# A change to a kernel

A Trainium2 kernel in raw Bass. Each change is traced through the code before it is run; then its result is given, and at the end why.

## The inputs

From the reference program:

~~~python
kernel_name = 'mk_gnn_resnorm_d4_gnn_r32_a871b1'
~~~

The reference program's inputs, by name, type and shape:

~~~text
x: float32 [50000, 96]
src: int32 [50000]
dst: int32 [50000]
edge_attr_32: float32 [50000, 32]
edge_attr_4: float32 [50000, 4]
L0_gnn_W0: float32 [2, 96, 96]
L0_gnn_b0: float32 [2, 96]
L0_gnn_W1: float32 [2, 96, 96]
L0_gnn_b1: float32 [2, 96]
L0_gnn_W2: float32 [2, 192, 96]
L0_gnn_b2: float32 [2, 96]
L1_gnn_qW: float32 [96, 96]
L1_gnn_kW: float32 [96, 96]
L1_gnn_vW: float32 [96, 96]
L2_gnn_W_node: float32 [96, 96]
L2_gnn_b_node: float32 [96]
L2_gnn_g_node: float32 [96]
L2_gnn_beta_node: float32 [96]
L2_gnn_W_edge: float32 [4, 96]
L2_gnn_b_edge: float32 [96]
L2_gnn_g_edge: float32 [96]
L2_gnn_beta_edge: float32 [96]
L2_gnn_W_msg: float32 [288, 96]
L2_gnn_b_msg: float32 [96]
L2_gnn_g_msg: float32 [96]
L2_gnn_beta_msg: float32 [96]
L3_gnn_We: float32 [32, 96]
L3_gnn_be: float32 [96]
L3_gnn_W1: float32 [96, 96]
L3_gnn_b1: float32 [96]
L3_gnn_W2: float32 [96, 96]
L3_gnn_b2: float32 [96]
L3_gnn_gamma: float32 [96]
L3_gnn_beta: float32 [96]
~~~

## The kernel

This version passes the check below. Parts that the changes do not touch are left out, as marked.

~~~python
import concourse.bass as bass
from concourse import mybir
from contextlib import ExitStack
F32 = mybir.dt.float32
I32 = mybir.dt.int32
ALU = mybir.AluOpType
ACT = mybir.ActivationFunctionType
AX = mybir.AxisListType
N = 50000
D = 96
W = D + 1
HEADS = 4
DH = D // HEADS
M = D + HEADS
P = 128
TILES = N // P
TAIL = N - TILES * P
GT = 3
GR = 10
LAPS = TILES // (GT * GR)
GROUPS = LAPS * GR
RING = 5
PAIRS = GROUPS // 2
STEP = 8
SLOTS = TILES + 2
DUMP = N
HALF_TABLE = SLOTS * 5 // 8
# ... lines 28 to 30 left out
class Phase(ExitStack):
    count = 0
    def __init__(self, nc):
        super().__init__()
        self.nc = nc
        Phase.count += 1
        self.tag = f"p{Phase.count}_"
        self.sems = []
    def sbuf(self, name, shape, dt):
        return self.enter_context(self.nc.sbuf_tensor(self.tag + name, shape, dt))
    def psum(self, name, shape, dt):
        return self.enter_context(self.nc.psum_tensor(self.tag + name, shape, dt))
    def semaphore(self, name):
# ... lines 44 to 51 left out
class Count:
    def __init__(self, ctx, nc, name, unit=1):
        self.sem = ctx.semaphore(name)
        self.unit = unit
        nc.sync.sem_inc(self.sem, START * unit)
    def done(self, g):
        return (g + (START + 1)) * self.unit
    def free(self, g, ring):
        return (g + (START + 1 - ring)) * self.unit
class DmaRing:
    def __init__(self, ctx, nc, name, dmas=1, pool=False, ring=RING):
        self.ring = ring
        self.sems = [ctx.semaphore(f"{name}{s}") for s in range(ring)]
        self.inc = 16 * dmas
        self.first = 1 if pool else 2
        if not pool:
            for s in self.sems:
                nc.sync.sem_inc(s, self.inc)
    def sem(self, k):
        return self.sems[k % self.ring]
    def done(self, i, k):
        return (i * (GR // self.ring) + (k // self.ring + self.first)) * self.inc
    def free(self, i, k):
        return (i * (GR // self.ring) + (k // self.ring + 1)) * self.inc
def wait_apart(eng, steady, *waits):
    held = [v if isinstance(v, int) else eng.snap(eng.to_reg(v)) for _, v in waits]
    eng.wait_ge(steady, 1)
    for (sem, _), value in zip(waits, held):
        eng.wait_ge(sem, value)
def laps(eng, stages):
    most = max(max(leads) if isinstance(leads, tuple) else leads for leads, _ in stages)
    def group(g):
        return (g // GR, g % GR, *(LAST if g == GROUPS else FULL)) if 0 <= g <= GROUPS else None
    def beside(g):
        for leads, step in stages:
            if isinstance(leads, tuple):
                groups = [group(g + lead) for lead in leads]
                if any(groups):
                    step(*groups)
            elif group(g + leads):
                step(*group(g + leads))
    for g in range(-most, 0):
        beside(g)
    with eng.Fori(0, LAPS - 1) as i:
        for k in range(GR):
            for leads, step in stages:
                if isinstance(leads, tuple):
                    step(*((i + (k + lead) // GR, (k + lead) % GR, *FULL) for lead in leads))
                else:
                    step(i + (k + leads) // GR, (k + leads) % GR, *FULL)
    for g in range(GROUPS - GR, GROUPS + 1):
        beside(g)
def group_rows(dram, g, T, rows):
    if rows == TAIL:
        return dram[TILES * P:N, :].rearrange("(t p) f -> p t f", t=1)
    return dram[bass.ds(g * (GT * P), GT * P), :].rearrange("(t p) f -> p t f", p=P)
def group_cols(dram, g, rows):
    if rows == TAIL:
        return dram[:, TILES * P:N]
    return dram[:, bass.ds(g * (GT * P), GT * P)]
class Chip:
    pass
def gnn(nc, given, out):
    with ExitStack() as ctx:
        def sb(name, shape, dt=F32):
            return ctx.enter_context(nc.sbuf_tensor(name, shape, dt))
        def dram(name, shape, dt=F32):
            return nc.dram_tensor(name, shape, dt, kind="Internal").ap()
        c = Chip()
        c.iota256 = sb("iota256", [P, 2 * P])
        c.tile_base = sb("tile_base", [P, SLOTS])
# ... lines 123 to 129 stand in the diff
        c.w_dst = sb("w_dst", [D, D])
        c.w_feat = sb("w_feat", [D, D])
        c.w_edge4 = sb("w_edge4", [5, D])
        c.w_node = sb("w_node", [D, D])
        c.w_edge32 = sb("w_edge32", [33, D])
# ... lines 135 to 139 left out
        c.hop_tab = dram("steps_dram", [(PAIRS + 1), 2 * STEP], I32)
        c.att = [dram(f"att{h}", [P * SLOTS, M]) for h in range(2)]
        x1, x2, x3, x4 = (dram(f"x{l}", [N, D]) for l in range(1, 5))
        x0 = given["x"]
        c.src, c.src_cols, c.dst, c.dst_cols = (given[k] for k in ("src", "src_cols", "dst", "dst_cols"))
        with ExitStack() as early:
# ... lines 146 to 153 left out
            with nc.sbuf_tensor("node_tab", [P, SLOTS, W], F32) as c.node_tab:
                load_and_index(nc, c, given)
                edge_norm(nc, c, given)
                gather_sum(nc, c, x0, clear=c.att)
# ... lines 158 to 162 left out
        with nc.sbuf_tensor("node_tab2", [P, SLOTS, W], F32) as c.node_tab:
# ... lines 164 to 173 left out
def load_and_index(nc, c, given):
    with Phase(nc) as ctx:
        def sb(name, shape, dt=F32):
            return ctx.sbuf(name, shape, dt)
        def sem(name):
            return ctx.semaphore(name)
# ... lines 180 to 186 left out
        step_rows = sb("step_rows", [PAIRS + 1, 2, STEP], I32)
# ... lines 188 to 191 left out
        mix = ctx.psum("mix", [P, 4, 512], F32)
# ... lines 193 to 209 left out
        tail = slice(TILES * P, N)
        src, dst = given["src"], given["dst"]
        @block.sync
        def _(sp):
            sp.wait_ge(filled, 4)
            loads = [(hops[0:PAIRS, :], dst[0:TILES * P].rearrange("(i f) -> i f", i=PAIRS)),
                     (hops[PAIRS:PAIRS + 1, 0:P], dst[N - P:N].rearrange("(o f) -> o f", o=1)),
# ... lines 217 to 227 left out
            sp.dma_start(c.steps[:], c.hop_tab.rearrange("(o i) k -> o (i k)", o=1)).then_inc(steps_in, 16)
            sp.wait_ge(steps_in, 16)
        @block.gpsimd
        def _(pool):
            nc.gpsimd.iota(c.iota256[:], pattern=[[1, 2 * P]], base=0, channel_multiplier=0,
                           allow_small_or_imprecise_dtypes=True)
            nc.gpsimd.iota(c.tile_base[:], pattern=[[P, SLOTS]], base=0, channel_multiplier=0,
# ... lines 235 to 244 left out
            nc.gpsimd.memset(flat(c.node_tab[:, HALF_TABLE:SLOTS, :]), 0.0)
# ... lines 246 to 260 left out
        def _(dve):
# ... lines 262 to 265 left out
            nc.vector.memset(c.zeros[:], 0.0)
# ... lines 267 to 292 left out
            nc.vector.memset(flat(c.node_tab[:, 0:HALF_TABLE, :]), 0.0)
class Norm:
    def __init__(self, ctx, nc, name):
        self.nc = nc
        self.mv = ctx.sbuf(f"{name}_mv", [D, 2], F32)
        self.inv = ctx.sbuf(f"{name}_inv", [D, 1], F32)
        self.root = ctx.sbuf(f"{name}_root", [D, 1], F32)
        self.stepped = ctx.semaphore(f"{name}_stepped")
        self.rooted = ctx.semaphore(f"{name}_rooted")
# ... lines 302 to 318 left out
def flat(ap):
    return ap.rearrange("p a b -> p (a b)")
def record(stat, g):
    return flat(stat[:, bass.ds(g, 1), :])
def edge_norm(nc, c, given):
    with Phase(nc) as ctx:
        def sb(name, shape, dt=F32):
            return ctx.sbuf(name, shape, dt)
        def sem(name):
            return ctx.semaphore(name)
# ... lines 329 to 332 left out
        h_ps = ctx.psum("h_ps", [P, 2, 512], F32)
        fold_ps = ctx.psum("fold_ps", [P, 512], F32)
        norm = Norm(ctx, nc, "edge")
        feats_in = DmaRing(ctx, nc, "feats_in")
# ... lines 337 to 339 left out
        ones_set = sem("ones_set")
# ... lines 341 to 344 left out
        def _(sp):
            def load(i, k, T, rows):
                g = i * GR + k
                wait_apart(nc.sync, ones_set, (multiplied.sem, multiplied.free(g, RING)))
                sp.dma_start(feats[0:4, k % RING, 0:T * rows], group_cols(given["edge4_t"], g, rows))\
                    .then_inc(feats_in.sem(k), 16)
            sp.wait_ge(ones_set, 1)
# ... lines 352 to 375 left out
        def _(dve):
            nc.vector.memset(feats[:], 1.0).then_inc(ones_set, 1)
# ... lines 378 to 390 left out
def clear_table(nc, c):
    with Phase(nc) as ctx:
        block = ctx.enter_context(nc.Block())
        @block.vector
        def _(dve):
            nc.vector.memset(flat(c.node_tab[:, 0:HALF_TABLE, :]), 0.0)
        @block.gpsimd
        def _(pool):
            nc.gpsimd.memset(flat(c.node_tab[:, HALF_TABLE:SLOTS, :]), 0.0)
class NodeSum:
    def __init__(self, ctx, nc, c):
        self.nc, self.c, self.tag = nc, c, ctx.tag
# ... lines 403 to 424 stand in the diff
                nc.tensor.reg_load(more, c.steps[0:1, bass.ds(g * STEP + 4, 4)])
                for j in range(T):
                    count = nc.tensor.snap(more[j], min_val=0, max_val=TILES)
                    with nc.tensor.If(count > 0):
                        with nc.tensor.Fori(0, count):
# ... lines 430 to 447 stand in the diff
        far = nc.vector.alloc_register(self.tag + "far_steps_dve")
        near = [[nc.vector.alloc_register(self.tag + f"near_dve{s}_{j}") for j in range(4)] for s in range(2)]
        more = [nc.vector.alloc_register(self.tag + f"more_dve{j}") for j in range(4)]
        nc.vector.reg_mov(far, 0)
        first = {}
        def match(g, j, rows, base):
            t = g * GT + j
            dve.wait_ge(self.summed.sem, self.summed.free(t, GT))
            nc.vector.tensor_scalar(self.hot[0:rows, j, :], c.iota256[0:rows, :], c.tile_base[0:rows, bass.ds(base, 1)],
                                    c.dst_f[0:rows, bass.ds(t, 1)], ALU.add, ALU.is_equal).then_inc(self.hot_made.sem, 1)
        def add(g, k, j):
            t = g * GT + j
# ... lines 460 to 466 stand in the diff
            nc.vector.reg_load(near[k % 2], c.steps[0:1, bass.ds(g * STEP, 4)])
            match(g, 0, rows, nc.vector.snap(near[k % 2][0], min_val=0, max_val=TILES))
        def middle(i, k, T, rows):
            g = i * GR + k
            regs = near[k % 2]
            for j in range(T):
                first[j] = nc.vector.snap(regs[j], min_val=0, max_val=TILES)
            with nc.vector.If(nc.vector.snap(regs[3], min_val=0, max_val=TILES) > 0):
                nc.vector.reg_load(more, c.steps[0:1, bass.ds(g * STEP + 4, 4)])
                for j in range(T):
                    count = nc.vector.snap(more[j], min_val=0, max_val=TILES)
                    with nc.vector.If(count > 0):
                        with nc.vector.Fori(0, count) as n:
# ... lines 480 to 483 left out
                            dve.wait_ge(self.added.sem, self.added.free(g * GT, 1))
                            nc.vector.tensor_scalar(self.far_hot[0:rows, :], c.iota256[0:rows, 0:P],
                                                    c.tile_base[0:rows, bass.ds(tile, 1)],
                                                    c.dst_f[0:rows, bass.ds(t, 1)], ALU.add, ALU.is_equal)\
# ... lines 488 to 494 stand in the diff
                match(g, j, rows, first[j])
                add(g, k, j - 1)
        def end(i, k, T, rows):
            add(i * GR + k, k, T - 1)
        return start, middle, end
def gather_sum(nc, c, x, edge32_t=None, clear=()):
    with Phase(nc) as ctx:
        def sb(name, shape, dt=F32):
            return ctx.sbuf(name, shape, dt)
        def sem(name):
            return ctx.semaphore(name)
        rows_in = sb("rows_in", [P, RING, GT, W])
        idx = sb("idx", [P, GR, GT], I32)
        idx_in = DmaRing(ctx, nc, "idx_in", ring=GR)
        gathered = DmaRing(ctx, nc, "gathered", GT, pool=True)
        ones_set = sem("ones_set")
        node_sum = NodeSum(ctx, nc, c)
        if edge32_t is not None:
            feats = sb("feats", [33, RING, GT * P])
            msg = sb("msg", [P, 2, GT, W])
            pre_ps = ctx.psum("pre_ps", [P, 2, 512], F32)
            feats_in = DmaRing(ctx, nc, "feats_in")
            pre_made = Count(ctx, nc, "pre_made")
            msg_made = Count(ctx, nc, "msg_made")
        block = ctx.enter_context(nc.Block())
        @block.sync
        def _(sp):
            def load(i, k, T, rows):
                g = i * GR + k
                if edge32_t is not None:
                    wait_apart(nc.sync, ones_set, (pre_made.sem, pre_made.free(g, GR)))
                else:
                    wait_apart(nc.sync, ones_set, (node_sum.summed.sem,
                                                   node_sum.summed.free(g * GT + GT - 1, GT * GR)))
                sp.dma_start(idx[0:rows, k % GR, 0:T], idx_cols(c.src_cols, c.src, g, rows))\
                    .then_inc(idx_in.sem(k), 16)
            def load_feats(i, k, T, rows):
                g = i * GR + k
                wait_apart(nc.sync, ones_set, (pre_made.sem, pre_made.free(g, RING)))
                sp.dma_start(feats[0:32, k % RING, 0:T * rows], group_cols(edge32_t, g, rows))\
                    .then_inc(feats_in.sem(k), 16)
            sp.wait_ge(ones_set, 1)
            laps(nc.sync, [(0, load)] if edge32_t is None else [(3, load), (0, load_feats)])
        @block.gpsimd
        def _(pool):
            used = pre_made if edge32_t is not None else node_sum.summed
# ... lines 541 to 544 left out
            def gather(i, k, T, rows):
                take.next_group(k, [used_at])
                idx_value, used_value = take.value(idx_at), take.value(used_at)
                pool.wait_ge(ones_set, 1)
# ... lines 549 to 555 left out
        def _(pe):
            pe.wait_ge(ones_set, 1)
            def pre(i, k, T, rows):
# ... lines 559 to 562 left out
                for j in range(T):
                    to = pre_ps[0:rows, k % 2, j * D:(j + 1) * D]
                    nc.tensor.matmul(to, feats[:, k % RING, j * P:j * P + rows], c.w_edge32[:], start=True, stop=False)
                    last = nc.tensor.matmul(to, c.ident[0:rows, 0:rows], rows_in[0:rows, k % RING, j, 0:D],
                                            start=False, stop=True)
                last.then_inc(pre_made.sem, 1)
            if edge32_t is not None:
                add_up = node_sum.on_tensor(pe, lambda k, j, rows: msg[0:rows, k % 2, j, :],
                                            lambda i, k: pe.wait_ge(msg_made.sem, msg_made.done(i * GR + k)))
            else:
                add_up = node_sum.on_tensor(pe, lambda k, j, rows: rows_in[0:rows, k % RING, j, :],
# ... lines 574 to 588 stand in the diff
                def rectify(i, k, T, rows):
                    g = i * GR + k
                    act.wait_ge(pre_made.sem, pre_made.done(g))
                    act.wait_ge(node_sum.summed.sem, node_sum.summed.free(g * GT + GT - 1, 2 * GT))
                    nc.scalar.activation(msg[0:rows, k % 2, 0:T, 0:D],
# ... lines 594 to 597 left out
        def _(dve):
# ... lines 599 to 601 left out
            nc.vector.memset(rows_in[:, :, :, D:W], 1.0).then_inc(ones_set, 1)
            start, middle, end = node_sum.on_vector(dve)
            laps(nc.vector, [(0, middle), (1, start), (0, end)])
def idx_cols(cols, whole, g, rows):
    if rows == TAIL:
        return whole[TILES * P:N].rearrange("(p o) -> p o", o=1)
    return cols[:, bass.ds(g * GT, GT)]
def gather_tile(nc, to, table, idx):
    return nc.gpsimd.indirect_dma_start(out=to, out_offset=None, in_=table,
                                        in_offset=bass.IndirectOffsetOnAxis(ap=idx, axis=0))
class PoolTakes:
    def __init__(self, nc, tag):
        self.nc, self.tag = nc, tag
        self.rings = []
        self.made = 0
# ... lines 617 to 627 left out
    def value(self, at):
        return self.nc.gpsimd.snap(at[0])
class RowNorm:
    def __init__(self, ctx, nc, c, name, steady, factor=None):
        def sb(what, shape):
            return ctx.sbuf(f"{name}_{what}", shape, F32)
        self.nc, self.c, self.factor, self.steady = nc, c, factor, steady
        self.stat = sb("stat", [P, 2, GT, 6])
        self.mv = sb("mv", [P, 2, GT, 2])
        self.dev = sb("dev", [P, 2, GT])
        self.root = sb("root", [P, 2, GT])
        self.bias = sb("bias", [P, 2, GT])
        self.stat_made = Count(ctx, nc, f"{name}_stat_made")
        self.mv_made = Count(ctx, nc, f"{name}_mv_made")
        self.dev_made = Count(ctx, nc, f"{name}_dev_made")
        self.root_made = Count(ctx, nc, f"{name}_root_made")
        self.bias_made = Count(ctx, nc, f"{name}_bias_made")
    def records(self, g, b, T, rows, tile):
        for j in range(T):
            last = self.nc.vector.bn_stats(self.stat[0:rows, b, j, :], tile(j))
        last.then_inc(self.stat_made.sem, 1)
    def moments(self, g, b, T, rows):
        wait_apart(self.nc.vector, self.steady, (self.stat_made.sem, self.stat_made.done(g)))
        for j in range(T):
            last = self.nc.vector.bn_aggr(self.mv[0:rows, b, j, :], self.stat[0:rows, b, j, :])
        last.then_inc(self.mv_made.sem, 1)
# ... lines 654 to 668 left out
    def apply(self, act, g, b, T, rows, tile, to):
# ... lines 670 to 674 left out
        for j in range(T):
            bias = self.bias[0:rows, b, j:j + 1] if biased else 0.0
            last = self.nc.scalar.activation(to(j), tile(j), ACT.Identity if biased else ACT.Copy, bias=bias,
                                             scale=self.root[0:rows, b, j:j + 1])
        return last
def measure_rows(*parts):
    for norm, g, b, T, rows, tile in parts:
        norm.records(g, b, T, rows, tile)
    for norm, g, b, T, rows, _ in parts:
        norm.moments(g, b, T, rows)
def finish_rows(dve, *parts):
    for norm, g, b, T, rows in parts:
        norm.invert(dve, g, b, T, rows)
    for norm, g, b, T, rows in parts:
        norm.make_bias(dve, g, b, T, rows)
def take_sums(nc, c, steady, taken, used, sums, g, k, T):
    wait_apart(nc.gpsimd, steady, (used.sem, used.free(g, 2)))
    tiles = GT if T == GT else 2
# ... lines 693 to 699 stand in the diff
    return last
def mix_nodes(nc, c, x, x_out, layer, first):
    with Phase(nc) as ctx:
        def sb(name, shape, dt=F32):
            return ctx.sbuf(name, shape, dt)
# ... lines 705 to 709 left out
        x_t_ps = ctx.psum("x_t_ps", [P, 2, 512], F32)
        s_t_ps = ctx.psum("s_t_ps", [P, 2, 512], F32)
        y_ps = ctx.psum("y_ps", [P, 2, 512], F32)
        ones_set = ctx.semaphore("ones_set")
        loaded = DmaRing(ctx, nc, "loaded")
        stored = DmaRing(ctx, nc, "stored")
# ... lines 716 to 722 left out
        spread = RowNorm(ctx, nc, c, "spread", ones_set, factor=D / (D - 1))
        if first is not None:
            first_in = sb("first_in", [P, RING, GT, D])
            z = sb("z", [P, 2, GT, D])
            first_loaded = DmaRing(ctx, nc, "first_loaded")
            z_made = Count(ctx, nc, "z_made")
            norm = RowNorm(ctx, nc, c, "norm", ones_set)
        block = ctx.enter_context(nc.Block())
        @block.sync
        def _(sp):
            def load(i, k, T, rows):
                g = i * GR + k
                wait_apart(nc.sync, ones_set, (x_turned.sem, x_turned.free(g, RING)))
                sp.dma_start(x_in[0:rows, k % RING, 0:T, 0:D], group_rows(x, g, T, rows)).then_inc(loaded.sem(k), 16)
                if first is not None:
                    wait_apart(nc.sync, ones_set, (z_made.sem, z_made.free(g, RING)))
                    sp.dma_start(first_in[0:rows, k % RING, 0:T, :], group_rows(first, g, T, rows))\
                        .then_inc(first_loaded.sem(k), 16)
            sp.wait_ge(ones_set, 1)
# ... lines 742 to 744 left out
        def _(pool):
            def take(i, k, T, rows):
                take_sums(nc, c, ones_set, taken, s_turned, sums, i * GR + k, k, T)
            laps(nc.gpsimd, [(0, take)])
        @block.tensor
        def _(pe):
# ... lines 751 to 760 left out
            def mix(i, k, T, rows):
# ... lines 762 to 766 left out
                for j in range(T):
                    to = y_ps[0:rows, k % 2, j * D:(j + 1) * D]
                    nc.tensor.matmul(to, x_t[:, k % 2, j * P:j * P + rows], c.mix_self[layer][:], start=True, stop=False)
                    last = nc.tensor.matmul(to, s_t[:, k % 2, j * P:j * P + rows], c.mix_near[layer][:],
                                            start=False, stop=True)
                last.then_inc(mixed.sem, 1)
            pe.wait_ge(ones_set, 1)
            laps(nc.tensor, [(1, turn), (0, mix)])
        @block.scalar
        def _(act):
# ... lines 777 to 792 left out
            def store(i, k, T, rows):
                g = i * GR + k
                act.wait_ge(res_made.sem, res_made.done(g))
                nc.scalar.dma_start(group_rows(x_out, g, T, rows), res[0:rows, k % RING, 0:T, :])\
# ... lines 797 to 806 left out
        def _(dve):
# ... lines 808 to 823 left out
            def join(i, k, T, rows):
# ... lines 825 to 828 left out
                for j in range(T):
                    last = nc.vector.scalar_tensor_tensor(z[0:rows, k % 2, j, :], y_ps[0:rows, k % 2, j * D:(j + 1) * D],
                                                          spread.root[0:rows, k % 2, j:j + 1],
                                                          first_in[0:rows, k % RING, j, :], ALU.mult, ALU.add)
                last.then_inc(z_made.sem, 1)
# ... lines 834 to 843 left out
            nc.vector.memset(x_in[:, :, :, D:W], 1.0).then_inc(ones_set, 1)
# ... lines 845 to 848 left out
def attention_edges(nc, c, x):
    with Phase(nc) as ctx:
        def sb(name, shape, dt=F32):
            return ctx.sbuf(name, shape, dt)
        def ps(name):
            return ctx.psum(name, [P, 512], F32)
# ... lines 855 to 864 left out
        pay = sb("pay", [P, 2, GT, M])
        same = sb("same", [P, RING, GT, P])
        before = sb("before", [P, GT, P])
# ... lines 868 to 870 left out
        total = sb("total", [P, RING, GT, M])
# ... lines 872 to 874 left out
        idx_in = DmaRing(ctx, nc, "idx_in", 2, ring=GR)
        sources_in = DmaRing(ctx, nc, "sources_in")
        gathered = DmaRing(ctx, nc, "gathered", 2 * GT, pool=True)
# ... lines 878 to 898 left out
        def _(sp):
# ... lines 900 to 906 left out
            def load_sources(i, k, T, rows):
# ... lines 908 to 910 left out
                row = (c.src[TILES * P:N] if rows == TAIL else c.src[bass.ds(g * (GT * P), GT * P)])
                sp.dma_start(sources[0:rows, k % RING, 0:n], row.rearrange("(o f) -> o f", o=1).to_broadcast([rows, n]))\
# ... lines 913 to 916 left out
        def _(pool):
# ... lines 918 to 921 left out
            added = [nc.gpsimd.alloc_register(f"added{h}") for h in range(2)]
            nc.gpsimd.iota(dump_rows[:], pattern=[[0, 1]], base=DUMP, channel_multiplier=1).then_inc(dump_set, 1)
            pool.wait_ge(dump_set, 1)
            for h in range(2):
                nc.gpsimd.indirect_dma_start(
                    out=c.att[h], out_offset=bass.IndirectOffsetOnAxis(ap=dump_rows[:], axis=0),
                    in_=flat(c.zeros[:])[:, 0:M], in_offset=None, compute_op=ALU.add).then_inc(scattered[h], 16)
                nc.gpsimd.reg_mov(added[h], 16)
# ... lines 930 to 933 left out
            def scatter(j, k, T, rows, total_value):
                h = (GT * k + j) % 2
                added_value = nc.gpsimd.snap(added[h])
# ... lines 937 to 941 left out
                nc.gpsimd.indirect_dma_start(
                    out=c.att[h], out_offset=bass.IndirectOffsetOnAxis(ap=target[0:rows, k % RING, j:j + 1], axis=0),
                    in_=total[0:rows, k % RING, j, :], in_offset=None, compute_op=ALU.add).then_inc(scattered[h], 16)
                nc.gpsimd.reg_add(added[h], added[h], 16)
            def move(of_gather, of_scatter):
# ... lines 947 to 956 left out
                    take.next_group(1, [total_at])
                    total_value = take.value(total_at)
                for j in range(GT):
                    if of_scatter and j < of_scatter[2]:
                        scatter(j, *of_scatter[1:], total_value)
# ... lines 962 to 968 stand in the diff
        def _(pe):
            def turn(i, k, T, rows):
                g = i * GR + k
                pe.wait_ge(gathered.sem(k), gathered.done(i, k))
                pe.wait_ge(s_copied.sem, s_copied.free(g, 1))
# ... lines 974 to 977 left out
            def project(i, k, T, rows):
# ... lines 979 to 982 left out
                for j in range(T):
                    for n, (to, side) in enumerate(((q_ps, s_t), (k_ps, d_t), (v_ps, d_t))):
                        last = nc.tensor.matmul(to[0:rows, j * D:(j + 1) * D], side[:, k % 2, j * P:j * P + rows],
                                                c.qkv[:, n * D:(n + 1) * D], start=True, stop=True)
                last.then_inc(projected.sem, 1)
            def sum_up(i, k, T, rows):
# ... lines 989 to 991 left out
                for j in range(T):
                    last = nc.tensor.matmul(total_ps[0:rows, j * M:(j + 1) * M], same[0:rows, k % RING, j, 0:rows],
                                            pay[0:rows, k % 2, j, :], start=True, stop=True)
                last.then_inc(totalled.sem, 1)
# ... lines 996 to 998 left out
        def _(act):
# ... lines 1000 to 1005 left out
            def copy_q(i, k, T, rows):
# ... lines 1007 to 1009 left out
                nc.scalar.copy(flat(q[0:rows, 0:T, :]), q_ps[0:rows, 0:T * D]).then_inc(q_copied.sem, 1)
# ... lines 1011 to 1016 left out
            def copy_total(i, k, T, rows):
# ... lines 1018 to 1021 left out
                nc.scalar.copy(flat(total[0:rows, k % RING, 0:T, :]), total_ps[0:rows, 0:T * M]).then_inc(total_copied.sem, 1)
            laps(nc.scalar, [(2, copy_s), (1, copy_q), (1, weigh), (0, copy_total)])
        @block.vector
        def _(dve):
            def match(i, k, T, rows):
# ... lines 1027 to 1029 left out
                for j in range(T):
                    last = nc.vector.tensor_scalar(same[0:rows, k % RING, j, 0:rows],
                                                   sources[0:rows, k % RING, j * P:j * P + rows],
                                                   c.src_f[0:rows, bass.ds(g * GT + j, 1)], None, ALU.is_equal)
                last.then_inc(matched.sem, 1)
                dve.wait_ge(matched.sem, matched.done(g))
                dve.wait_ge(total_copied.sem, total_copied.free(g, RING))
                for j in range(T):
                    last = nc.vector.scalar_tensor_tensor(before[0:rows, j, 0:rows], same[0:rows, k % RING, j, 0:rows], 1.0,
                                                          c.lower[0:rows, 0:rows], ALU.mult, ALU.mult,
                                                          accum_out=repeats[0:rows, k % RING, j:j + 1])
                last.then_inc(counted.sem, 1)
                dve.wait_ge(counted.sem, counted.done(g))
                nc.vector.scalar_tensor_tensor(target_f[0:rows, k % RING, 0:T], repeats[0:rows, k % RING, 0:T], 0.0,
                                               c.to_dump[0:rows, bass.ds(g * GT, T)], ALU.is_gt, ALU.mult)\
# ... lines 1045 to 1047 left out
                nc.vector.tensor_tensor(target[0:rows, k % RING, 0:T], target_f[0:rows, k % RING, 0:T],
                                        c.src_f[0:rows, bass.ds(g * GT, T)], ALU.add).then_inc(aimed.sem, 1)
# ... lines 1050 to 1055 left out
            def score_edges(i, k, T, rows):
# ... lines 1057 to 1059 left out
                nc.vector.tensor_tensor(flat(qk[0:rows, 0:T, :]), flat(q[0:rows, 0:T, :]), k_ps[0:rows, 0:T * D],
# ... lines 1061 to 1063 left out
                nc.vector.tensor_reduce(score[0:rows, 0:T * HEADS],
                                        flat(qk[0:rows, 0:T, :]).rearrange("p (h f) -> p h f", f=DH), AX.X, ALU.add)\
# ... lines 1066 to 1069 left out
            def pay_edges(i, k, T, rows):
# ... lines 1071 to 1074 left out
                nc.vector.tensor_copy(pay[0:rows, k % 2, 0:T, D:M], w.rearrange("p (t h) -> p t h", h=HEADS))
                for j in range(T):
                    last = nc.vector.tensor_tensor(
                        pay[0:rows, k % 2, j, 0:D].rearrange("p (h f) -> p h f", f=DH),
                        v_ps[0:rows, j * D:(j + 1) * D].rearrange("p (h f) -> p h f", f=DH),
                        w[:, j * HEADS:(j + 1) * HEADS].rearrange("p (h o) -> p h o", o=1).to_broadcast([rows, HEADS, DH]),
                        ALU.mult)
                last.then_inc(paid.sem, 1)
            nc.vector.memset(before[:], 0.0).then_inc(ready, 1)
            laps(nc.vector, [(2, match), (2, copy_d), (1, score_edges), (1, pay_edges)])
def attention_nodes(nc, c, x, x_out):
    with Phase(nc) as ctx:
        def sb(name, shape, dt=F32):
            return ctx.sbuf(name, shape, dt)
        att_in = sb("att_in", [P, RING, GT, M])
        att_in2 = sb("att_in2", [P, RING, GT, M])
# ... lines 1091 to 1097 left out
        x_t_ps = ctx.psum("x_t_ps", [P, 2, 512], F32)
        f_ps = ctx.psum("f_ps", [P, 2, 512], F32)
        ready = ctx.semaphore("ready")
        loaded = DmaRing(ctx, nc, "loaded", 3)
        att_whole = Count(ctx, nc, "att_whole")
        stored = DmaRing(ctx, nc, "stored")
# ... lines 1104 to 1116 left out
        def _(sp):
            def load(i, k, T, rows):
                g = i * GR + k
                wait_apart(nc.sync, ready, (z_made.sem, z_made.free(g, RING)))
                for h, to in enumerate((att_in, att_in2)):
                    sp.dma_start(to[0:rows, k % RING, 0:T, :], group_rows(c.att[h], g, T, rows)).then_inc(loaded.sem(k), 16)
                sp.dma_start(x_in[0:rows, k % RING, 0:T, :], group_rows(x, g, T, rows)).then_inc(loaded.sem(k), 16)
# ... lines 1124 to 1142 left out
        def _(act):
# ... lines 1144 to 1160 left out
            def store(i, k, T, rows):
                g = i * GR + k
                act.wait_ge(res_made.sem, res_made.done(g))
                nc.scalar.dma_start(group_rows(x_out, g, T, rows), res[0:rows, k % RING, 0:T, :])\
# ... lines 1165 to 1169 left out
        def _(pool):
            def see(i, k, T, rows):
# ... lines 1172 to 1174 left out
                for j in range(T):
                    last = nc.gpsimd.tensor_tensor(
                        seen[0:rows, k % 2, j, :].rearrange("p (h f) -> p h f", f=DH),
                        att_in[0:rows, k % RING, j, 0:D].rearrange("p (h f) -> p h f", f=DH),
                        share[0:rows, k % 2, j, :].rearrange("p (h o) -> p h o", o=1).to_broadcast([rows, HEADS, DH]),
                        ALU.mult)
                last.then_inc(seen_made.sem, 1)
            laps(nc.gpsimd, [(0, see)])
        @block.vector
        def _(dve):
            nc.vector.memset(share[:], 0.0).then_inc(ready, 1)
            def add_up(i, k, T, rows):
                g = i * GR + k
                dve.wait_ge(loaded.sem(k), loaded.done(i, k))
                whole = flat(att_in[0:rows, k % RING, 0:T, :])
                nc.vector.tensor_tensor(whole, whole, flat(att_in2[0:rows, k % RING, 0:T, :]), ALU.add)\
                    .then_inc(att_whole.sem, 1)
            def divide(i, k, T, rows):
# ... lines 1193 to 1195 left out
                at = share[0:rows, k % 2, 0:T, :]
                nc.vector.tensor_scalar(at, att_in[0:rows, k % RING, 0:T, D:M], 1e-8, None, ALU.add)\
                    .then_inc(floored.sem, 1)
                dve.wait_ge(floored.sem, floored.done(g))
                nc.vector.reciprocal(at, at).then_inc(shared.sem, 1)
            def join(i, k, T, rows):
# ... lines 1202 to 1204 left out
                nc.vector.scalar_tensor_tensor(flat(z[0:rows, k % 2, 0:T, :]), flat(x_in[0:rows, k % RING, 0:T, :]), 2.0,
                                               flat(seen[0:rows, k % 2, 0:T, :]), ALU.mult, ALU.add)\
# ... lines 1207 to 1216 left out
def message_edges(nc, c, x, edge4_t):
    with Phase(nc) as ctx:
        def sb(name, shape, dt=F32):
            return ctx.sbuf(name, shape, dt)
# ... lines 1221 to 1229 left out
        s_t_ps, d_t_ps, f_t_ps, m_t_ps, msg_ps = (ctx.psum(n, [P, 512], F32)
                                                  for n in ("s_t_ps", "d_t_ps", "f_t_ps", "m_t_ps", "msg_ps"))
        ready = ctx.semaphore("ready")
        idx_in = DmaRing(ctx, nc, "idx_in", 2, ring=GR)
        feats_in = DmaRing(ctx, nc, "feats_in")
        gathered = DmaRing(ctx, nc, "gathered", 2 * GT, pool=True)
        turned = Count(ctx, nc, "turned")
        s_copied = Count(ctx, nc, "s_copied")
        d_copied = Count(ctx, nc, "d_copied")
        f_made = Count(ctx, nc, "f_made")
        multiplied = Count(ctx, nc, "multiplied")
        m_made = Count(ctx, nc, "m_made")
        counted = Count(ctx, nc, "counted")
        turned_back = Count(ctx, nc, "turned_back")
        msg_made = Count(ctx, nc, "msg_made")
        node_sum = NodeSum(ctx, nc, c)
        block = ctx.enter_context(nc.Block())
        @block.sync
        def _(sp):
            def load(i, k, T, rows):
                g = i * GR + k
                wait_apart(nc.sync, ready, (turned.sem, turned.free(g, GR)))
                sp.dma_start(idx[0:rows, k % GR, 0, 0:T], idx_cols(c.src_cols, c.src, g, rows))\
# ... lines 1253 to 1278 left out
        def _(pe):
# ... lines 1280 to 1302 left out
            def turn_back(i, k, T, rows):
# ... lines 1304 to 1306 left out
                for j in range(T):
                    last = nc.tensor.transpose(msg_ps[0:rows, j * D:(j + 1) * D], m_t[:, k % 2, j * P:j * P + rows],
                                               c.ident[0:D, 0:D])
                last.then_inc(turned_back.sem, 1)
            add_up = node_sum.on_tensor(pe, lambda k, j, rows: msg[0:rows, k % 2, j, :],
# ... lines 1312 to 1315 left out
        def _(act):
# ... lines 1317 to 1328 left out
            def copy_back(i, k, T, rows):
                g = i * GR + k
                act.wait_ge(turned_back.sem, turned_back.done(g))
                act.wait_ge(node_sum.summed.sem, node_sum.summed.free(g * GT + GT - 1, 2 * GT))
# ... lines 1333 to 1336 left out
        def _(dve):
# ... lines 1338 to 1349 left out
            start, middle, end = node_sum.on_vector(dve)
            laps(nc.vector, [(3, copy_d), (2, count), (0, middle), (1, start), (0, end)])
def message_nodes(nc, c, x, x_out):
    with Phase(nc) as ctx:
        def sb(name, shape, dt=F32):
            return ctx.sbuf(name, shape, dt)
# ... lines 1356 to 1368 left out
        x_t_ps = ctx.psum("x_t_ps", [P, 2, 512], F32)
        s_t_ps = ctx.psum("s_t_ps", [P, 2, 512], F32)
        f_t_ps = ctx.psum("f_t_ps", [P, 512], F32)
        z_ps = ctx.psum("z_ps", [P, 2, 512], F32)
        small_ps = ctx.psum("small_ps", [P, 512], F32)
# ... lines 1374 to 1379 left out
        loaded = DmaRing(ctx, nc, "loaded")
        stored = DmaRing(ctx, nc, "stored")
# ... lines 1382 to 1393 left out
        def _(sp):
            def load(i, k, T, rows):
                g = i * GR + k
                wait_apart(nc.sync, ready, (x_turned.sem, x_turned.free(g, RING)))
                sp.dma_start(x_in[0:rows, k % RING, 0:T, 0:D], group_rows(x, g, T, rows)).then_inc(loaded.sem(k), 16)
# ... lines 1399 to 1407 left out
        def _(pe):
# ... lines 1409 to 1430 left out
            def join(i, k, T, rows):
# ... lines 1432 to 1435 left out
                for j in range(T):
                    to = z_ps[0:rows, k % 2, j * D:(j + 1) * D]
                    at = slice(j * P, j * P + rows)
                    nc.tensor.matmul(to, x_t[:, k % 2, at], keep_x[:], start=True, stop=False)
                    nc.tensor.matmul(to, s_t[:, k % 2, at], scale_m[:], start=False, stop=False)
                    last = nc.tensor.matmul(to, f_t[:, k % 2, at], scale_n[:], start=False, stop=True)
                last.then_inc(joined.sem, 1)
            laps(nc.tensor, [(3, turn), (2, project), (1, join)])
        @block.scalar
        def _(act):
# ... lines 1446 to 1463 left out
            def store(i, k, T, rows):
                g = i * GR + k
                act.wait_ge(res_made.sem, res_made.done(g))
                nc.scalar.dma_start(group_rows(x_out, g, T, rows), res[0:rows, k % RING, 0:T, :])\
# ... lines 1468 to 1498 left out
def mlp_nodes(nc, c, x):
    with Phase(nc) as ctx:
        def sb(name, shape, dt=F32):
            return ctx.sbuf(name, shape, dt)
# ... lines 1503 to 1506 left out
        h_t_ps = ctx.psum("h_t_ps", [P, 2, 512], F32)
# ... lines 1508 to 1523 left out
        def _(sp):
            def load(i, k, T, rows):
                g = i * GR + k
                wait_apart(nc.sync, ready, (h_made.sem, h_made.free(g, RING)))
                sp.dma_start(x_in[0:rows, k % RING, 0:T, :], group_rows(x, g, T, rows)).then_inc(loaded.sem(k), 16)
# ... lines 1529 to 1531 left out
        def _(pool):
            def join(i, k, T, rows):
                g = i * GR + k
                wait_apart(nc.gpsimd, ready, (loaded.sem(k), loaded.done(i, k)), (turned.sem, turned.free(g, 2)))
                nc.gpsimd.tensor_tensor(h[0:rows, k % 2, 0:T, :], x_in[0:rows, k % RING, 0:T, :],
                                        c.node_tab[0:rows, bass.ds(g * GT, T), 0:D], ALU.add).then_inc(h_made.sem, 1)
            laps(nc.gpsimd, [(0, join)])
        @block.tensor
        def _(pe):
# ... lines 1541 to 1552 left out
            def two(i, k, T, rows):
# ... lines 1554 to 1559 left out
                for j in range(T):
                    last = nc.tensor.matmul(h2_ps[0:rows, k % 2, j * D:(j + 1) * D], r_t[:, k % 2, j * P:j * P + rows],
                                            c.w2[:], start=True, stop=True)
                last.then_inc(second.sem, 1)
# ... lines 1564 to 1594 left out
def out_nodes(nc, c, x, out):
    with Phase(nc) as ctx:
        def sb(name, shape, dt=F32):
            return ctx.sbuf(name, shape, dt)
# ... lines 1599 to 1620 left out
        def _(sp):
            def load(i, k, T, rows):
                g = i * GR + k
                wait_apart(nc.sync, ready, (z_made.sem, z_made.free(g, RING)))
                sp.dma_start(x_in[0:rows, k % RING, 0:T, :], group_rows(x, g, T, rows)).then_inc(loaded.sem(k), 16)
# ... lines 1626 to 1629 left out
        def _(pe):
            pe.wait_ge(diag_made, 2)
            for n in range(2):
                last = nc.tensor.matmul(rows_ps[:, n * D:(n + 1) * D], c.ones[0:D, :], diag[:, n, :], start=True, stop=True)
            last.then_inc(spread_out, 1)
# ... lines 1635 to 1660 left out
        def _(dve):
# ... lines 1662 to 1666 left out
            for n, to in enumerate((scale, shift)):
                for j in range(GT):
                    last = nc.vector.tensor_copy(to[:, j, :], rows_ps[:, n * D:(n + 1) * D])
            last.then_inc(ready, 1)
            def add_shift(i, k, T, rows):
# ... lines 1672 to 1674 left out
                nc.vector.tensor_tensor(u, u, flat(shift[0:rows, 0:T, :]), ALU.add).then_inc(shifted.sem, 1)
# ... lines 1676 to 1689 left out
def wait_stores(sp, stored):
    for k in range(RING):
        last = max(g for g in range(GROUPS + 1) if g % RING == k)
        sp.wait_ge(stored.sem(k), stored.done(last // GR, last % GR))
# ... lines 1694 to 1735 left out
~~~

## The check

Each version is built for the chip and then run in the instruction-level simulator with its race detector on. The run must end, and the outputs must be finite and agree with the reference within bounds. A version can fail by a data race, a semaphore race, a deadlock, NaN or inf, wrong values, a read of memory that it has not written, or a refusal by the build. The simulator fills memory that was never written with NaN and refuses most reads of bytes that still belong to an earlier tile. The race detector takes semaphore waits and drains, with what follows from them, as order. Queue order serves between TensorE's matmuls and transposes, except in the row-tile case below; on another engine it does not order a compute instruction's write after an earlier compute instruction's read, whatever the distance. It also counts as data races, when nothing orders them, two engines on one PSUM bank and 32-partition quadrant, reads included; two matmuls from different row tiles of one tiling mode into one bank and quadrant; and two Pool instructions in which different Q7 cores both read or both write the same 16 partitions, the cores being counted from each operand's start partition. A wait on an engine's compute instruction covers its earlier compute instructions. Most reads of SBUF or PSUM bytes last written under another tensor's name are refused, padding included.

## Change 1, to the kernel above

~~~diff
--- before.py
+++ after.py
@@ -123,7 +123,7 @@
         c.ident = sb("ident", [P, P])
         c.ones = sb("ones", [P, P])
         c.eps = sb("eps", [P, 1])
-        c.zeros = sb("zeros", [P, GT, W])
+        c.zeros = sb("zeros", [P, GT, M])
         c.dst_f = sb("dst_f", [P, TILES + 1])
         c.steps = sb("steps", [1, (GROUPS + 2) * STEP], I32)
         c.w_src = sb("w_src", [W, D])
@@ -403,22 +403,26 @@
         self.hot = ctx.sbuf("hot", [P, GT, 2 * P], F32)
         self.far_hot = ctx.sbuf("far_hot", [P, P], F32)
         self.acc = ctx.psum("acc", [P, 2, 512], F32)
-        self.far_acc = ctx.psum("far_acc", [P, 512], F32)
         self.hot_made = Count(ctx, nc, "hot_made")
         self.summed = Count(ctx, nc, "summed")
         self.added = Count(ctx, nc, "added")
         self.far_matched = ctx.semaphore("far_matched")
         self.far_summed = ctx.semaphore("far_summed")
         self.far_added = ctx.semaphore("far_added")
+    def acc_of(self, j):
+        at = j % 2 * 2 * W
+        return self.acc[:, j // 2, at:at + 2 * W]
     def on_tensor(self, pe, rows_of, wait_rows):
         nc, c = self.nc, self.c
         far = nc.tensor.alloc_register(self.tag + "far_steps_pe")
         any_far = nc.tensor.alloc_register(self.tag + "any_far_pe")
         more = [nc.tensor.alloc_register(self.tag + f"more_pe{j}") for j in range(4)]
         nc.tensor.reg_mov(far, 0)
+        def load_flag(g):
+            nc.tensor.reg_load(any_far, c.steps[0:1, bass.ds(g * STEP + 3, 1)])
+        load_flag(0)
         def step(i, k, T, rows):
             g = i * GR + k
-            nc.tensor.reg_load(any_far, c.steps[0:1, bass.ds(g * STEP + 3, 1)])
             some = nc.tensor.snap(any_far, min_val=0, max_val=TILES)
             wait_rows(i, k)
             with nc.tensor.If(some > 0):
@@ -430,18 +434,20 @@
                             nc.tensor.reg_add(far, far, 1)
                             now = nc.tensor.snap(far)
                             pe.wait_ge(self.far_matched, now)
-                            nc.tensor.matmul(self.far_acc[:, 0:W], self.far_hot[0:rows, :], rows_of(k, j, rows),
+                            nc.tensor.matmul(self.acc[:, 1, 2 * W:3 * W], self.far_hot[0:rows, :], rows_of(k, j, rows),
                                              start=True, stop=True).then_inc(self.far_summed, 1)
                             pe.wait_ge(self.far_added, now)
             for j in range(T):
                 t = g * GT + j
                 pe.wait_ge(self.hot_made.sem, self.hot_made.done(t))
-                pe.wait_ge(self.added.sem, self.added.free(t, 2))
+                pe.wait_ge(self.added.sem, self.added.free(t, GT))
                 for h in range(2):
-                    last = nc.tensor.matmul(self.acc[:, (GT * k + j) % 2, h * W:(h + 1) * W],
+                    last = nc.tensor.matmul(self.acc_of(j)[:, h * W:(h + 1) * W],
                                             self.hot[0:rows, j, h * P:(h + 1) * P], rows_of(k, j, rows),
                                             start=True, stop=True)
                 last.then_inc(self.summed.sem, 1)
+                if j == 1:
+                    load_flag(g + 1)
         return step
     def on_vector(self, dve):
         nc, c = self.nc, self.c
@@ -460,7 +466,7 @@
             dve.wait_ge(self.added.sem, self.added.free(t, 1))
             dve.wait_ge(self.summed.sem, self.summed.done(t))
             at = c.node_tab[:, bass.ds(first[j], 2), :]
-            nc.vector.tensor_tensor(at, at, self.acc[:, (GT * k + j) % 2, 0:2 * W].rearrange("p (a b) -> p a b", a=2),
+            nc.vector.tensor_tensor(at, at, self.acc_of(j)[:, :].rearrange("p (a b) -> p a b", a=2),
                                     ALU.add).then_inc(self.added.sem, 1)
         def start(i, k, T, rows):
             g = i * GR + k
@@ -488,7 +494,7 @@
                                 .then_inc(self.far_matched, 1)
                             dve.wait_ge(self.far_summed, now)
                             at = c.node_tab[:, bass.ds(tile, 1), :]
-                            nc.vector.tensor_tensor(at, at, self.far_acc[:, 0:W].rearrange("p (a b) -> p a b", a=1),
+                            nc.vector.tensor_tensor(at, at, self.acc[:, 1, 2 * W:3 * W].rearrange("p (a b) -> p a b", a=1),
                                                     ALU.add).then_inc(self.far_added, 1)
                             dve.wait_ge(self.far_added, now)
             for j in range(1, T):
@@ -574,15 +580,21 @@
                                             lambda i, k: pe.wait_ge(gathered.sem(k), gathered.done(i, k)))
             laps(nc.tensor, [(1, pre), (0, add_up)] if edge32_t is not None else [(0, add_up)])
         if clear:
-            cleared = sem("cleared")
+            cleared = DmaRing(ctx, nc, "cleared", len(clear))
+            dump_cleared = sem("dump_cleared")
             @block.scalar
             def _(act):
-                width, times = 280, SLOTS * M // 280
+                def zero(i, k, T, rows):
+                    g = i * GR + k
+                    wait_apart(nc.scalar, ones_set, (node_sum.summed.sem, node_sum.summed.done(g * GT)))
+                    for table in clear:
+                        nc.scalar.dma_start(group_rows(table, g, T, rows), c.zeros[0:rows, 0:T, :])\
+                            .then_inc(cleared.sem(k), 16)
+                laps(nc.scalar, [(0, zero)])
                 for table in clear:
-                    nc.scalar.dma_start(table.rearrange("(p a) f -> p (a f)", p=P).rearrange("p (a b) -> p a b", b=width),
-                                        flat(c.zeros[:])[:, 0:width].rearrange("p (o b) -> p o b", o=1)
-                                        .to_broadcast([P, times, width])).then_inc(cleared, 16)
-                act.wait_ge(cleared, 16 * len(clear))
+                    nc.scalar.dma_start(table[N:N + P, :], c.zeros[:, 0, :]).then_inc(dump_cleared, 16)
+                wait_stores(act, cleared)
+                act.wait_ge(dump_cleared, 16 * len(clear))
         if edge32_t is not None:
             @block.scalar
             def _(act):
@@ -693,7 +705,7 @@
     at = c.node_tab[:, bass.ds(g * GT, tiles), :]
     nc.gpsimd.tensor_copy(sums[:, k % 2, 0:tiles, :], at).then_inc(taken.sem, 1)
     wait_apart(nc.gpsimd, steady, (taken.sem, taken.done(g)))
-    nc.gpsimd.tensor_copy(at, c.zeros[:, 0:tiles, :])
+    nc.gpsimd.tensor_copy(at, c.zeros[:, 0:tiles, 0:W])
 def transposed(nc, to, T, rows, cols, tile, ident):
     for j in range(T):
         last = nc.tensor.transpose(to[0:cols, j * P:j * P + rows], tile(j), ident[0:rows, 0:rows])
@@ -962,7 +974,7 @@
                     if of_gather and 0 < j + 1 < of_gather[2]:
                         for side in range(2):
                             gather(side, j + 1, *of_gather[1:])
-            laps(nc.gpsimd, [((3, 0), move)])
+            laps(nc.gpsimd, [((4, 0), move)])
             for h in range(2):
                 pool.wait_ge(scattered[h], 16 * (1 + (TILES + 2 - h) // 2))
         @block.tensor
~~~

### Trace

1. The hunks, in order.
 - `c.zeros` grows from [P, GT, W] to [P, GT, M]: 36 bytes more per partition.
 - `NodeSum.__init__`: `far_acc` (one PSUM bank) goes; `acc_of(j)` maps j to bank `j // 2` at column `j % 2 * 2 * W`.
 - `on_tensor`: the flag load moves out of the step's head into `load_flag(0)`, and then after j == 1 for g + 1.
 - `on_tensor`, matmuls: the far matmul goes to `acc[:, 1, 2W:3W]`; the near ones go to `acc_of(j)`; the wait becomes `added.free(t, GT)`.
 - `on_vector`: both adds read the new places.
 - `gather_sum`: the clearing of the tables becomes one small DMA per group and table, with ring `cleared`, semaphore `dump_cleared` and a closing `wait_stores`.
 - `take_sums`: the zeros operand is cut to `0:W`.
 - Attention edges: the gather lead goes from 3 to 4.

2. Zeros. W = 97, M = 100. `nc.vector.memset(c.zeros[:], 0.0)` fills the whole new shape. The scatter source `flat(c.zeros[:])[:, 0:M]` is 100 of 300 columns. `take_sums` copies `c.zeros[:, 0:tiles, 0:W]`, which has the shape of `at`, [P, tiles, 97]. Shapes agree and the bytes are written under the same name.

3. The PSUM layout. j = 0: bank 0, columns 0:194. j = 1: bank 0, columns 194:388. j = 2: bank 1, columns 0:194. Far: bank 1, columns 194:291. All lie within 512 columns, and each matmul stays inside one bank. `start=True` in a shared bank clears only the written-bits, and no near or far matmul accumulates, so the values survive.

4. The flag register. N = 50000, so TILES = 390, TAIL = 80, GROUPS = 130, LAPS = 13. `load_flag(0)` precedes the loop; step 0 snaps it, and after the j = 1 matmuls loads the flag for group 1. Group 129 loads that of 130, within the 132 records of `c.steps`. The tail group has T = 1 and never reaches j == 1, so nothing is loaded past it. The snap comes before the reload, and `some` is used before it too. No stale flag appears.

5. The clearing DMAs. Ring `cleared` has inc 32, and a first value of 32 from the sync engine. Slot 0 takes groups 0, 5, ..., 130, which is 27 groups: 32 + 27·32 = 28·32. `done(13, 0)` = (26 + 0 + 2)·32 = 28·32. Slot 1 ends at group 126: `done(12, 6)` = (24 + 1 + 2)·32 = 27·32, against 32 + 26·32. These agree. Only the final full counts are waited on, so DMAs in flight sharing a slot do no harm. Group rows cover 0..49999 and the extra pair covers 50000..50127, inside P·SLOTS = 50176. The dump rows are `base=DUMP` plus the partition, at most 50127. The wait on `summed.done(g * GT)` is met by the first tile of that group, so the scalar queue moves on; for g = 130 that is tile 390, which the tail makes.

6. Near matmuls against near adds: does anything order the j = 1 matmul against the add of j = 0, now that both use bank 0? On Vector, `middle` runs `match(g, j, rows, first[j])` and then `add(g, k, j - 1)`. For g = 0: `start` has issued match 0; `middle` issues match 1, add 0, match 2, add 1; then `start` for group 1 issues match 3; `end` issues add 2.
 On TensorE, tile 0 goes through and increments `summed`. Tile 1 waits on `self.hot_made.done(1)`, given by match 1, and on `self.added.free(1, GT)`, which asks for the add of tile -2 and is met by the starting count.

7. So tile 1's two matmuls start once match 1 is complete. Add 0 waits `added.free(0, 1)`, which is met, and `summed.done(0)`, which tile 0 has supplied. Add 0 reads bank 0, columns 0:194, on all 128 partitions, while tile 1 writes bank 0, columns 194:388, on all 128 partitions. Match 1 precedes add 0 in the Vector queue, so the wait for match 1 does not cover add 0. `summed.done(0)` does not cover the matmuls of tile 1. Neither side waits for the other.

8. What did the old code have? Tile t used bank `t % 2` in effect (GR·GT = 30 is even) and waited `added.free(t, 2)`, the add of the last tile in the same bank. The new wait asks for t - 3, which protects only the same columns. The Trainium skill says a different address in the same bank and quadrant still collides between TensorE writes and VectorE reads, and that the guard must be by bank and quadrant. Disjoint columns therefore do not close this.

9. A middle group repeats it: g = 60, tile 181 waits for the add of 178, while the add of 180 reads bank 0 unordered. At the tail, T = 1, so no j = 1 exists there. Other pairs: tile 3 (bank 0) against add 1 (bank 0). Match 3 follows add 1 on the Vector queue, and the wait on match 3 covers it. Tile 2 in bank 1 against add 1 in bank 0 is no conflict. Tile 5 (bank 1) against add 2: `added.free(5, 3)` asks for exactly add 2.

10. The far matmul in bank 1 against add 2 of the previous group: the far match waits `self.added.free(g * GT, 1)`, meaning all earlier adds. The far matmul follows `far_matched`, and TensorE then waits for `far_added` before near tiles. Ordered.

11. The gather lead of 4 in attention: gather g + 4 with a ring of 5 needs the slot of group g - 1. The gather's own waits are in lines left out, so no verdict rests there. That phase also comes long after `gather_sum`.

12. Weighing. The counts of `cleared`, the flag load and the zeros all close. The unordered pair, tile 1's matmul and add 0 in PSUM bank 0, arises in the first group of the first `gather_sum` and returns in every full group, on every schedule, since no wait links them. The values would likely be right if the access were merely interleaved, but the detector counts the bank conflict. The forecast is a PSUM bank data race.

Verdict before the run: it fails with a data race (chance of passing: 4 in 100).

### Result

The version failed with a data race.

~~~text
PsumBankConflict: PSUM bank conflict (core 0): DVE READ(p3_acc) and the earlier PE WRITE(p3_acc) both use PSUM bank 0, partitions 0-31, and nothing orders them: the earlier instruction is PE instruction #141 and engine DVE is only synchronized with PE instructions through #139.
Prior Instruction I-1423 :  PE Matmult out=[dt.float32@p3_acc_set+291:[[1024, 128], [1, 97]]] in=[dt.float32@p3_rows_in_set+97:[[1455, 128], [1, 97]], dt.float32@p3_hot_set+384:[[768, 128], [1, 128]]] start_tensor_calc=True stop_tensor_calc=True tile_size=(128, 128) tile_position=(0, 0)  update:S[p3_summed]++1
Current Instruction I-3685 : DVE TensorTensor out=[dt.float32@node_tab_set:R[DVE_tmp_3690][[38024, 128], [1, 194]]] in=[dt.float32@node_tab_set:R[DVE_tmp_3690][[38024, 128], [1, 194]], dt.float32@p3_acc_set:[[1024, 128], [1, 194]]] op=AluOpType.add  update:S[p3_added]++1
~~~

## Trying a fix

Step 7 found it: PE #141, writing `p3_acc` at column 291 = 3·97, is tile 1's second matmul. The DVE read at column 0 is add 0, synchronized with PE only through #139. Step 8 names the faulty `added.free(t, GT)`; j = 1 must await the immediately preceding add.

~~~diff
--- before.py
+++ after.py
@@ -441,5 +441,5 @@
                 t = g * GT + j
                 pe.wait_ge(self.hot_made.sem, self.hot_made.done(t))
-                pe.wait_ge(self.added.sem, self.added.free(t, GT))
+                pe.wait_ge(self.added.sem, self.added.free(t, 1 if j == 1 else GT))
                 for h in range(2):
                     last = nc.tensor.matmul(self.acc_of(j)[:, h * W:(h + 1) * W],
~~~

Tile j = 1 now starts after add 0 has read bank 0. Add 0 needs only `summed` of tile 0 and follows match 1, so no cycle arises. Match 3 follows add 1, and tile 5 still waits for add 2, so the other bank pairs stay ordered. The new `cleared` DMAs and the attention gather lead of 4, partly in lines left out, were hidden by the early stop and remain the risk. Chance of passing: 84 in 100.

The patched version deadlocked.

~~~text
DeadlockException: Deadlock detected!
simulate(): machine quiescent with 5 timeline(s) still parked — deadlock:
  The program has branches, so an instruction said to be still to come may never run.
  Core 0: ACT is stuck at I-3455 (EventSemaphore, just after kernel.py:595): p3_cleared0 (Sem122) is 864 and must be >= 896. Everything found on this core that adds to it has run; ACT I-3449 (DMACopy, kernel.py:591) is the last in program order.
  Core 0: PL is stuck at I-7688 (EventSemaphore, just before kernel.py:49): barrier_Pool_Activation_PE_DVE_SP_gather (Sem96) is 3 and must be >= 4. ACT I-7679 (Drain) would add 1, but comes 4 instructions after I-3455, where ACT is stuck; 92 more instructions would add to it.
[cut]
~~~

### A second try, on top of the first

The bank fault is gone from the message; the first fault had hidden a wrong count. ACT, just after line 595, awaits 896 on `p3_cleared0`, which stands at 864; its last adding DMA has run. Slot 0 takes 27 groups with two DMAs of 16 each: 27·32 = 864. `done(13, 0)` adds a seed: (26 + 0 + 2)·32 = 896. Step 5 assumed that seed. The change's `DmaRing(ctx, nc, "cleared", len(clear))` stands after `block = ctx.enter_context(nc.Block())`, unlike the other printed rings, so its `nc.sync.sem_inc` likely never takes effect. The repair must make seed and target agree. This ring never calls `free`, so it needs no seed: `pool=True` omits it and sets `first` to 1. Slot 0 then awaits 27·32, the others 26·32. The cut part is unknown.

~~~diff
--- before.py
+++ after.py
@@ -581,5 +581,5 @@
             laps(nc.tensor, [(1, pre), (0, add_up)] if edge32_t is not None else [(0, add_up)])
         if clear:
-            cleared = DmaRing(ctx, nc, "cleared", len(clear))
+            cleared = DmaRing(ctx, nc, "cleared", len(clear), pool=True)
             dump_cleared = sem("dump_cleared")
             @block.scalar
~~~

The waits now equal the full increments, 864 on slot 0 and 832 on slots 1 to 4, whatever became of the omitted seed, so ACT should reach the barrier. `dump_cleared` needs only its own 32. What follows is untested: reading the cleared tables and the attention gather lead of 4, whose waits stand partly in lines left out. Those carry the remaining risk. Chance of passing: 83 in 100.

The patched version passed the check.

The pass confirms both repairs in the simulator, with no run on a chip. The first gives tile 1 the missing order and gives up the overlap of its matmuls with add 0; the second makes target and increments agree and gives up nothing. "Add 0 needs only `summed` of tile 0" is false: it also waits for `added.free(0, 1)`, already met. The "likely" in the account of why the seed was missing is a guess.

## Why change 1 failed

The rule, from the Trainium skill's PSUM page, is that two engines on one bank and quadrant collide even at disjoint columns. Before the change, `(GT * k + j) % 2` put adjacent tiles in different banks, and `free(t, 2)` ordered the reuse of each.

A chip is exposed too: overlapping accesses raise `PSUM_COLLISION`, and colliding reads mostly return wrong data (not run).

The second fault has its own rule: the target of a closing wait is the seed that really reached the semaphore plus the increments. A ring that only counts completions needs no seed.

The trace in hindsight. The forecast was right, and for the right cause. Steps 6 and 7 decided it and hold: they ran `middle` by hand and found tile 1 free to write bank 0 while add 0 reads it. Tile 181 does wait for the add of 178.

The count of `cleared` in step 5, and the statement in step 12 that it closes, did not hold. They took the seed of `cleared` as given, but the first patched version stopped without that seed. The trace did not examine that `cleared` is created after the Block is opened, which is the likely explanation.

Step 11 rested on left-out lines. The patched version keeps the lead of 4, the flag move, the shared banks and the DMA clearing, and it passed with them together; none was tested alone.

To carry over. When accumulators are packed into fewer PSUM banks, check every access by one engine against each access by another to the same bank and quadrant, reads included and not only in the same columns, and see that some wait, direct or through what follows from it, orders each pair. When a wait's target includes a seed, check that the seed is really applied where the semaphore is made.
